# A change to a kernel

A Trainium2 kernel in raw Bass for eight cores. Each change is traced through the code before it is run; then its result is given, and at the end why.

## The inputs

From the reference program:

~~~python
kernel_name = 'mk_prb_d1_jaxref_1024_7b6613'
~~~

The reference program's inputs, by name, type and shape, before any split over the cores:

~~~text
L0_attn_x: float32 [16, 2048, 1024]
L0_attn_wq: float32 [1024, 1024]
L0_attn_wk: float32 [1024, 1024]
L0_attn_wv: float32 [1024, 1024]
L0_attn_wo: float32 [1024, 1024]
L0_attn_pope_bias: float32 [16, 64]
L0_ffn_cn_w1: float32 [1024, 1024]
L0_ffn_cn_b1: float32 [1024]
L0_ffn_cn_w2: float32 [1024, 512]
L0_ffn_cn_b2: float32 [512]
L0_ffn_cn_w3: float32 [512, 256]
L0_ffn_cn_b3: float32 [256]
L0_ffn_cn_w4: float32 [256, 1]
L0_ffn_cn_b4: float32 [1]
L0_ffn_gc_w1: float32 [1024, 512]
L0_ffn_gc_b1: float32 [512]
L0_ffn_gc_w2: float32 [512, 256]
L0_ffn_gc_b2: float32 [256]
L0_ffn_gc_w3: float32 [256, 1]
L0_ffn_gc_b3: float32 [1]
L0_ffn_adaptive_range: float32 [1]
~~~

## The kernel

This version passes the check below. Parts that the changes do not touch are left out, as marked.

~~~python
import numpy as np
import ml_dtypes
import concourse.bass as bass
import concourse.mybir as mybir
from concourse.bass_utils import run_bass_kernel_spmd
F32 = mybir.dt.float32
BF16 = mybir.dt.bfloat16
AF = mybir.ActivationFunctionType
ALU = mybir.AluOpType
AX = mybir.AxisListType
PI = float(np.pi)
S, BATCH, DM, NH = 2048, 2, 1024, 16
D = DM // NH
CK = DM // 128
NP = NH // 2
TB = S // 128
SQC = 1024
QT = 512
NCH = S // QT
VD = D + 2
VW = NP * VD
C_B1, C_B2, C_B3, C_GB1, C_GB2, C_B4, C_GB3, C_AR, C_POPE, N_SM = 0, 8, 12, 14, 18, 20, 21, 22, 23, 31
class Order:
    def __init__(self):
        self.stages = []
        self.uses = {}
        self.counts = {}
        self.index = {}
        self.place = {}
        self.w = 0
    def add(self, kind, *key, bank=None):
        self.counts[kind] = self.counts.get(kind, 0) + 1
        self.index[(kind,) + key] = self.counts[kind]
        if bank:
            self.uses[bank] = self.uses.get(bank, 0) + 1
            self.place[(kind,) + key] = (bank, self.uses[bank])
        self.stages.append((kind, key))
    def wbank(self):
        self.w += 1
        return f"w{self.w % 2}"
    def nth(self, kind, *key):
        return self.index[(kind,) + key]
    def at(self, kind, *key):
        return self.place[(kind,) + key]
def order_of_work():
    o = Order()
    def qk_unit(s, j, w, ch):
        got = [("qk", s, j, w, ch, c) for c in range(CK)]
        got.append(("qexp", s, j, w, ch))
        got.append(("ln1p", s, j, w, ch))
        if ch % 2:
            got.append(("rope", s, j, w, ch // 2))
        return got
    def v_unit(s, half, tb):
        return [("v", s, half, tb, c) for c in range(CK)] + [("vev", s, half, tb)]
    def put(st):
        first = st[0] in ("qk", "v") and st[-1] == 0
        o.add(*st, bank=o.wbank() if first else None)
    def pv(s, n, turns):
        j, i = n // 64, n % 64
        key = (s, j, i // 32, i // 16 % 2, i % 16)
        if i % 16 == 0:
            o.add("pvstart", *key[:4], bank="pv0")
            o.uses["pv1"] = o.uses.get("pv1", 0) + 1
        o.add("pv", *key)
        if i % 16 == 15:
            o.add("evac", *key[:4])
            if key[2]:
                turns.append((s, j, key[3]))
    def attention(s):
        turns = []
        def turn():
            o.add("otr", *turns.pop(0), bank=o.wbank())
        def turn_then_put(st):
            if turns and st[0] in ("qk", "v") and st[-1] == 0:
                turn()
            put(st)
        for j in range(NP):
            fills = []
            if j + 1 < NP:
                for u in range(8):
                    fills += qk_unit(s, j + 1, u // 4, u % 4)
                    if j < 4 and u % 2:
                        fills += v_unit(s, 1, 4 * j + u // 2)
            k = 0
            while k < len(fills):
                if fills[k][0] == "ln1p":
                    tail = [fills.pop(k)]
                    if k < len(fills) and fills[k][0] == "rope":
                        tail.append(fills.pop(k))
                    k = min(k + 2, len(fills))
                    fills[k:k] = tail
                    k += len(tail)
                else:
                    k += 1
            side = {}
            if j == 0:
                side.setdefault(0, []).append(("ld_wv", s, 1))
            if j + 2 < NP:
                side.setdefault(0, []).append(("ld_wqk", s, j + 2))
            if j == 0:
                side.setdefault(0, []).append(("ones1", s))
            if j + 1 < NP:
                for r, i in enumerate((9, 10, 11, 27)):
                    side.setdefault(i, []).append(("ktab", s, j + 1, r))
            if j == 1:
                for c, i in enumerate((12, 15, 29, 31, 45, 47, 60, 62)):
                    side.setdefault(i, []).append(("gcsum", s, c))
            if s == 0 and 2 <= j < 6:
                for b in range(4):
                    tb = 4 * (j - 2) + b
                    side.setdefault(0 + 16 * b, []).append(("ldu", tb, 0))
                    side.setdefault(12 + 16 * b, []).append(("stat", 1, tb))
            if s == 0 and j == 6:
                side.setdefault(10, []).append(("rstd", 1))
            if j == NP - 1:
                side.setdefault(0, []).extend([("ld_w1", s), ("ld_wo", s), ("ld_gw1", s)])
                side.setdefault(40, []).append(("gc1", s))
            mm = [k for k, st in enumerate(fills) if st[0] in ("qk", "v")]
            total, given, pos, held = len(mm), 0, 0, []
            for i in range(64):
                n = j * 64 + i
                o.add("score", s, j, i // 32, i // 16 % 2, i % 16)
                ahead = 0
                while i % 16 == 2 and ahead < 4 and given < total and n > 2:
                    if fills[pos][0] in ("qk", "v"):
                        given += 1
                        ahead += 1
                    turn_then_put(fills[pos])
                    pos += 1
                if n >= 2:
                    pv(s, n - 2, turns)
                for st in side.get(i, ()):
                    if st[0] == "ldu":
                        o.add(*st, bank=f"u{st[1] % 2}")
                    elif st[0] == "gc1":
                        o.add(*st, bank=o.wbank())
                    else:
                        o.add(*st)
                if j == NP - 1 and i % 16 == 6 and turns:
                    turn()
                target = min(total, -(-total * (i + 1) // 60))
                while given < target or (pos < len(fills) and fills[pos][0] not in ("qk", "v")):
                    if fills[pos][0] in ("qk", "v"):
                        given += 1
                    if fills[pos][0] == "rope" and i % 16 in (14, 15, 0):
                        held.append(fills[pos])
                    else:
                        turn_then_put(fills[pos])
                    pos += 1
                while held and i % 16 not in (14, 15, 0):
                    put(held.pop(0))
            for st in held + fills[pos:]:
                put(st)
        for n in (NP * 64 - 2, NP * 64 - 1):
            pv(s, n, turns)
    def lnorm(s, tb):
        o.add("lnorm", s, tb)
        o.add("lntr", s, tb, bank=f"s{tb % 2}")
    for s in range(BATCH):
        o.add("ld_wv", s, 0)
        o.add("ld_wqk", s, 0)
        if s:
            o.add("ld_wqk", s, 1)
        o.add("vones", s)
        if s == 0:
# ... lines 167 to 173 left out
            def value_unit(t):
                if values and values[0] < t:
                    for st in v_unit(s, 0, values.pop(0)):
                        put(st)
                    return True
# ... lines 179 to 237 left out
        def unit(kind, q, ob):
            o.add(kind, s, q, ob, bank=o.wbank())
# ... lines 240 to 253 left out
        def fill(units):
            for kind, *key in units:
                if kind == "wo":
                    tb, h = key
                    while h == 0 and tb - 2 in due:
                        flush()
                    o.add("wo", s, tb, h, bank=f"s{tb % 2}" if h == 0 else None)
                    if h:
                        due.append(tb)
                else:
                    unit(kind, *key)
        def norm(tb):
            if s == 0:
                o.add("lnorm", 1, tb)
                if tb + 1 < TB:
                    o.add("ldu", tb + 1, 1, bank="u0")
        def norm_out(tb):
            if s == 0:
                o.add("lntr", 1, tb, bank=f"s{tb % 2}")
        def wo(tb):
            return [("wo", tb, 0), ("wo", tb, 1)]
        def vu(kind, q, lo=0, hi=CK):
            return [(kind, q, ob) for ob in range(lo, hi)]
# ... lines 277 to 285 left out
            def take(n):
                got, pool[:] = pool[:n], pool[n:]
                return got
# ... lines 289 to 340 left out
def build_program():
    nc = bass.Bass("TRN2", target_bir_lowering=False)
    def inp(name, shape):
        return nc.dram_tensor(name, shape, F32, kind="ExternalInput").ap()
# ... lines 345 to 352 left out
    out_d = nc.dram_tensor("out", [BATCH, S, DM], F32, kind="ExternalOutput").ap()
# ... lines 354 to 359 left out
    A = nc.alloc_sbuf_tensor
# ... lines 361 to 373 left out
    cf = [[A(f"cf{p}_{n}", [128, 4], F32) for n in ("m", "al", "be", "m1", "m2", "s", "br", "nbr", "mr", "k1", "k2")] for p in range(2)]
    regions = {}
    top = 0
    for name, size in (("xn", 32), ("ai", 16), ("v0", 24), ("v1", 24), ("qk", 32), ("tab", 24), ("w", 16), ("pt", 6), ("pvs", 8), ("u", 8), ("ex", 8)):
        regions[name] = top
        top += size * 1024
    base, _ = nc.bump_sbuf(top)
    def R(name, region, at, width, dtype):
        return nc.alloc_sbuf_tensor_at(name, [128, width], dtype, offset=base + regions[region] + at)
    K = 1024
    xn = R("xn", "xn", 0, CK * S, BF16)
    ai = [R(f"ai{j}", "ai" if j < 4 else "v0", (j % 4) * 4 * K, S, BF16) for j in range(NP)]
    V = [R("V0", "v0", 0, TB * VW, BF16), R("V1", "v1", 0, TB * VW, BF16)]
    lx = [R(f"lx{i}", "v1", i * 4 * K, DM, F32) for i in range(6)]
    xt = [R(f"xt{i}", "v1", i * 8 * K, DM, F32) for i in range(2)]
    yt = [R(f"yt{i}", "v1", i * 8 * K + 4 * K, DM, F32) for i in range(2)]
    nw1 = R("nw1", "v1", 16 * K, 4 * DM, BF16)
    qe = [[R(f"qe{p}_{h}", "qk", p * 16 * K + h * 4 * K, S, BF16) for h in range(2)] for p in range(2)]
    ke = [[R(f"ke{p}_{h}", "qk", p * 16 * K + 8 * K + h * 4 * K, S, BF16) for h in range(2)] for p in range(2)]
    gw1 = R("gw1", "qk", 0, CK * 512, F32)
    h1 = [R("h1A", "v0", 16 * K, CK * QT, BF16), R("h1B", "qk", 0, CK * QT, BF16)]
    h2, h3 = R("h2", "qk", 8 * K, 4 * QT, BF16), R("h3", "qk", 12 * K, 2 * QT, BF16)
    tz = R("tz", "qk", 14 * K, QT, F32)
    ut_ = [R("ua", "qk", 16 * K, CK * QT, BF16), R("ub", "pvs", 0, CK * QT, BF16)]
    vt_ = [R("va", "qk", 24 * K, CK * QT, BF16), R("vb", "ex", 0, CK * QT, BF16)]
    mx = [R("mx0", "pt", 4 * K, 2 * QT, BF16), R("mx1", "u", 4 * K, 2 * QT, BF16)]
    alb = R("alb", "u", 6 * K, QT, BF16)
    Tc, Ts = R("Tc", "tab", 0, S, BF16), R("Ts", "tab", 4 * K, S, BF16)
    TcK, TsK = R("TcK", "tab", 8 * K, S, BF16), R("TsK", "tab", 12 * K, S, BF16)
    mag = [R(f"mag{i}", "tab", (16 + 2 * i) * K, 1024, BF16) for i in range(2)]
    etmp = R("etmp", "tab", 20 * K, 1024, F32)
    woT = R("woT", "tab", 0, CK * DM, BF16)
    w2t = R("w2t", "tab", 16 * K, CK * 512, BF16)
    wqk = [R(f"wqk{i}", "w", i * 4 * K, 2 * CK * 128, BF16) for i in range(2)]
    wvt = R("wvt", "w", 8 * K, CK * 512, BF16)
    w1t = R("w1t", "w", 0, CK * DM, BF16)
    pt = [R(f"pt{i}", "pt", i * 2 * K, SQC, BF16) for i in range(3)]
    xnb = [R(f"xnb{i}", "pt", i * 2 * K, DM, BF16) for i in range(2)]
    att = [R(f"att{i}", "pvs", i * 2 * K, SQC, BF16) for i in range(2)]
    rec = [R(f"rec{i}", "pvs", (4 + i) * K, TB // 2, F32) for i in range(2)]
    ut = [R(f"ut{i}", "u", i * 4 * K, DM, F32) for i in range(2)]
    ps_s = [nc.alloc_psum_tensor(f"ps_s{i}", [128, 1024], F32) for i in range(2)]
    ps_pv = [nc.alloc_psum_tensor(f"ps_pv{i}", [128, 512], F32) for i in range(2)]
    ps_w = [nc.alloc_psum_tensor(f"ps_w{i}", [128, 512], F32) for i in range(2)]
    o = order_of_work()
    nth, at = o.nth, o.at
    LAST = TB * 4 * NP
    names = ("tabs_ld ident_ld small_ld wsm_ld wv_ld wqk_ld0 wqk_ld1 w1_ld wo_ld w2_ld gw1_ld "
             "l0_ld l1_ld l2_ld l3_ld l4_ld l5_ld u0_ld u1_ld x0_ld x1_ld out0_st out1_st "
             "w0_full w0_free w1_full w1_free s0_full s0_free s1_full s1_free pv0_full pv0_free pv1_full pv1_free "
             "score_full exp_done pv_done qexp_done ln1p_done rope_done ktab_done ones_done "
             "eps_set ang_done trig_a trig_done bst_done mv_done rln_done rs_done lnorm_done "
             "rcp_done gcsum_done hg_done gtmp_done cA_done cB_done "
             "tz_done cb_done tzt_done ct_done mix_step mix_done mixg_done al_step negw_done coef_step coef_done y_done twist_done").split()
    sem = {n: nc.alloc_semaphore(n) for n in names}
    def pw(bank):
        return ps_w[int(bank[1])]
    def pe_program(pe):
        def free(bank, n):
            if n > 1:
                pe.wait_ge(sem[f"{bank}_free"], n - 1)
        pe.wait_ge(sem["ident_ld"], 16)
        for kind, key in o.stages:
            if kind == "lntr":
# ... lines 438 to 442 left out
                for c in range(CK):
                    mm = pe.transpose(dst[:, c * 128:(c + 1) * 128], xnb[tb % 2][:, c * 128:(c + 1) * 128], ident[:])
                mm.then_inc(sem[f"{bank}_full"], 1)
            elif kind == "v":
                s, half, tb, c = key
                bank, n = at("v", s, half, tb, 0)
                if c == 0:
                    if tb == 0:
                        pe.wait_ge(sem["wv_ld"], 16 * nth("ld_wv", s, half))
                    if half == 0:
                        b, k = at("lntr", s, tb)
                        pe.wait_ge(sem[f"{b}_free"], k)
                    free(bank, n)
                mm = pe.matmul(pw(bank)[:], xn[:, c * S + tb * 128:c * S + (tb + 1) * 128], wvt[:, c * 512:(c + 1) * 512],
                               start=(c == 0), stop=(c == CK - 1))
                if c == CK - 1:
                    mm.then_inc(sem[f"{bank}_full"], 1)
            elif kind == "qk":
                s, j, w, ch, c = key
                bank, n = at("qk", s, j, w, ch, 0)
                if c == 0:
                    pe.wait_ge(sem[f"wqk_ld{j % 2}"], 16 * (s * 4 + j // 2 + 1))
                    if j == 0:
                        for tb in (4 * ch + 2, 4 * ch + 3):
                            b, k = at("lntr", s, tb)
                            pe.wait_ge(sem[f"{b}_free"], k)
                    free(bank, n)
                mm = pe.matmul(pw(bank)[:], wqk[j % 2][:, (w * CK + c) * 128:(w * CK + c + 1) * 128],
                               xn[:, c * S + ch * 512:c * S + (ch + 1) * 512], start=(c == 0), stop=(c == CK - 1))
                if c == CK - 1:
                    mm.then_inc(sem[f"{bank}_full"], 1)
            elif kind == "score":
                s, j, hh, sq, blk = key
                n = nth("score", *key)
                if hh == 0 and blk == 0:
                    pe.wait_ge(sem["rope_done"], max(nth("rope", s, j, 1, 1), nth("rope", s, j, 0, sq)))
# ... lines 479 to 483 left out
                    pe.wait_ge(sem["exp_done"], n - 2)
# ... lines 485 to 488 left out
                mm.then_inc(sem["score_full"], 1)
# ... lines 490 to 492 left out
                pe.wait_ge(sem["exp_done"], n)
                if blk == 0 and hh == 0 and sq == 0 and j % 4 == 0:
                    pe.wait_ge(sem["ones_done"], 2 * s + 1 + j // 4)
# ... lines 496 to 511 left out
                    mm.then_inc(sem["pv_done"], 1)
# ... lines 513 to 582 left out
            elif kind == "f3":
                s, q, it, ob = key
                bank, n = at(kind, *key)
                if ob == 0:
                    for kk in (2, 3):
                        hb, hn = at("f2", s, q, it, kk)
                        pe.wait_ge(sem[f"{hb}_free"], hn)
                free(bank, n)
                for k in range(4):
                    mm = pe.matmul(pw(bank)[:], w3t[:, k * 256 + ob * 128:k * 256 + (ob + 1) * 128], h2[:, k * QT:(k + 1) * QT],
                                   start=(k == 0), stop=(k == 3))
                mm.then_inc(sem[f"{bank}_full"], 1)
            elif kind in ("f4b", "f4t"):
                s, q, it = key
                bank, n = at(kind, *key)
                for kk in range(2):
                    hb, hn = at("f3", s, q, it, kk)
                    pe.wait_ge(sem[f"{hb}_free"], hn)
                free(bank, n)
                if kind == "f4b":
                    for k in range(2):
                        mm = pe.matmul(ps_pv[0][:], w4r[:, k * 128:(k + 1) * 128], h3[:, k * QT:(k + 1) * QT], start=(k == 0), stop=(k == 1))
                else:
                    for b in range(4):
                        for k in range(2):
                            mm = pe.matmul(ps_pv[1][:, b:b + 1], h3[:, k * QT + b * 128:k * QT + (b + 1) * 128], w4r[:, k * 128:k * 128 + 1],
                                           start=(k == 0), stop=(k == 1))
                mm.then_inc(sem[f"{bank}_full"], 1)
            elif kind == "wo":
                s, tb, h = key
                bank, n = at("wo", s, tb, 0)
                if h == 0:
                    if tb == 0:
                        pe.wait_ge(sem["wo_ld"], 16 * (s + 1))
                        for sq in range(2):
                            b, k = at("otr", s, NP - 1, sq)
                            pe.wait_ge(sem[f"{b}_free"], k)
                    free(bank, n)
                for c in range(CK):
                    mm = pe.matmul(ps_s[tb % 2][:, h * 512:(h + 1) * 512], ai[c][:, tb * 128:(tb + 1) * 128],
                                   woT[:, c * DM + h * 512:c * DM + (h + 1) * 512], start=(c == 0), stop=(c == CK - 1))
                if h:
                    mm.then_inc(sem[f"{bank}_full"], 1)
    s_used, v_bank, pv1_off, gone = {}, {}, {}, {"s0": 0, "s1": 0}
    for kind, key in o.stages:
        if (kind,) + key in o.place:
            b, n = at(kind, *key)
            gone[b] = n
            if kind == "v":
                v_bank[key[:3]] = (b, n)
        if kind == "score" and key[1:] == (0, 0, 0, 0):
            s_used[(kind,) + key] = (gone["s0"], gone["s1"])
        if kind == "pvstart" and key[1:] == (0, 0, 0):
            pv1_off[key[0]] = gone.get("pv1", 0) + 1 - gone["pv0"]
    def act_program(act):
        act.wait_ge(sem["ang_done"], 2)
        act.activation(sinb[:], ang[:], AF.Sin, bias=epsc[:, 2:3], scale=1.0)
        act.activation(negb[:], ang[:], AF.Abs, bias=epsc[:, 2:3], scale=1.0).then_inc(sem["trig_a"], 1)
        act.wait_ge(sem["trig_a"], 1)
        act.activation(cosb[:], negb[:], AF.Sin, bias=epsc[:, 1:2], scale=-1.0).then_inc(sem["trig_a"], 1)
        n_rln = 0
        for kind, key in o.stages:
            if kind == "stat" and key[0] == 0 or kind == "rstd":
                if kind == "stat":
                    s, tb = key
                    lo, hi, need = tb, tb + 1, nth("stat", s, tb)
                else:
                    lo, hi, need = TB, 2 * TB, nth("stat", 1, TB - 1)
                act.wait_ge(sem["mv_done"], need)
                act.activation(rs[:, lo:hi], mv[:, 2 * lo + 1:2 * hi:2], AF.Ln, bias=epsc[:, 0:1], scale=1.0).then_inc(sem["rln_done"], 1)
                n_rln += 1
                act.wait_ge(sem["rln_done"], n_rln)
                act.activation(rs[:, lo:hi], rs[:, lo:hi], AF.Exp, bias=0.0, scale=-0.5).then_inc(sem["rs_done"], 1)
            elif kind == "lntr":
                s, tb = key
                bank, n = at(kind, *key)
                act.wait_ge(sem[f"{bank}_full"], n)
                src = ps_s[tb % 2].bitcast(BF16)[:, 0:CK * 128].rearrange("p (c t) -> p c t", c=CK)
                dst = xn[:].rearrange("p (c t) -> p c t", c=CK)[:, :, tb * 128:(tb + 1) * 128]
                act.copy(dst, src).then_inc(sem[f"{bank}_free"], 1)
            elif kind == "vev" and key[1] == 0:
                s, half, tb = key
                bank, n = at("v", s, half, tb, 0)
                act.wait_ge(sem[f"{bank}_full"], n)
                dst = V[0][:, tb * VW:(tb + 1) * VW].rearrange("p (h d) -> p h d", d=VD)[:, :, 0:D]
                act.copy(dst, pw(bank)[:].rearrange("p (h d) -> p h d", d=D)).then_inc(sem[f"{bank}_free"], 1)
            elif kind == "qexp":
                s, j, w, ch = key
                bank, n = at("qk", s, j, w, ch, 0)
                act.wait_ge(sem[f"{bank}_full"], n)
                if nth(kind, *key) > 2:
                    act.wait_ge(sem["ln1p_done"], nth(kind, *key) - 2)
                e = nth(kind, *key) % 2 * 512
                act.activation(etmp[:, e:e + 512], pw(bank)[:], AF.Exp, bias=0.0, scale=1.0).then_inc(sem[f"{bank}_free"], 1)
            elif kind == "ln1p":
                s, j, w, ch = key
                n = nth(kind, *key)
                bank, k = at("qk", s, j, w, ch, 0)
                act.wait_ge(sem[f"{bank}_free"], k)
                half = nth("rope", s, j, w, ch // 2)
                if half > 2:
                    act.wait_ge(sem["rope_done"], half - 2)
                e, to = nth(kind, *key) % 2 * 512, ch % 2 * 512
                act.activation(mag[half % 2][:, to:to + 512], etmp[:, e:e + 512], AF.Ln, bias=1.0, scale=1.0).then_inc(sem["ln1p_done"], 1)
            elif kind == "score":
                s, j, hh, sq, blk = key
                n = nth("score", *key)
                act.wait_ge(sem["score_full"], n)
                if n > 3:
                    pb, pn = (n - 4) // 16, (n - 4) % 16
                    if pn == 15:
                        act.wait_ge(sem["pv1_full"], pv1_uses[pb])
                    else:
                        act.wait_ge(sem["pv_done"], (n - 3) - (n - 3) // 16)
                act.activation(pt[(n - 1) % 3][:], ps_s[blk % 2][:], AF.Exp, bias=-8.0, scale=0.125).then_inc(sem["exp_done"], 1)
            elif kind == "gca":
                (s,) = key
                b, k = at("gc1", s)
                act.wait_ge(sem[f"{b}_free"], k)
                for ob in range(4):
                    g = act.activation(hg1[:, ob:ob + 1], hgp[:, ob:ob + 1], AF.Gelu, bias=sm[:, C_GB1 + ob:C_GB1 + ob + 1], scale=1.0 / S)
                g.then_inc(sem["hg_done"], 1)
            elif kind == "gcb":
                (s,) = key
                act.wait_ge(sem["pv1_full"], at("gc2", s)[1])
                act.activation(hg2[:, 0:1], ps_pv[1][:, 0:1], AF.Gelu, bias=sm[:, C_GB2:C_GB2 + 1], scale=1.0)
                act.activation(hg2[:, 1:2], ps_pv[1][:, 1:2], AF.Gelu, bias=sm[:, C_GB2 + 1:C_GB2 + 2], scale=1.0).then_inc(sem["pv1_free"], 1)
            elif kind == "gcc":
                (s,) = key
                act.wait_ge(sem["pv1_full"], at("gc3", s)[1])
                if s:
                    act.wait_ge(sem["cA_done"], s)
                act.activation(tgf[:], ps_pv[1][:, 0:1], AF.Tanh, bias=gtmp[:, 0:1], scale=0.5).then_inc(sem["pv1_free"], 1)
            elif kind == "u":
                s, q, ob = key
                bank, n = at(kind, *key)
                act.wait_ge(sem[f"{bank}_full"], n)
                act.activation(h1[q % 2][:, ob * QT:(ob + 1) * QT], pw(bank)[:], AF.Gelu, bias=sm[:, C_B1 + ob:C_B1 + ob + 1], scale=1.0)
                act.copy(ut_[q % 2][:, ob * QT:(ob + 1) * QT], pw(bank)[:]).then_inc(sem[f"{bank}_free"], 1)
            elif kind == "mix":
                s, q, it, g = key
# ... lines 724 to 726 left out
                for e in range(2):
                    ob = 2 * g + e
                    act.activation(h1[q % 2][:, ob * QT:(ob + 1) * QT], src[:, e * QT:(e + 1) * QT], AF.Gelu,
                                   bias=sm[:, C_B1 + ob:C_B1 + ob + 1], scale=1.0).then_inc(sem["mixg_done"], 1)
            elif kind in ("f2", "f3"):
                s, q, it, ob = key
                bank, n = at(kind, *key)
                dst, off = {"f2": (h2, C_B2), "f3": (h3, C_B3)}[kind]
                act.wait_ge(sem[f"{bank}_full"], n)
                act.activation(dst[:, ob * QT:(ob + 1) * QT], pw(bank)[:], AF.Gelu, bias=sm[:, off + ob:off + ob + 1], scale=1.0).then_inc(sem[f"{bank}_free"], 1)
            elif kind == "f4b":
                s, q, it = key
                bank, n = at(kind, *key)
                act.wait_ge(sem["pv0_full"], n)
                if nth(kind, *key) > 1:
                    act.wait_ge(sem["cb_done"], nth(kind, *key) - 1)
                act.activation(tz[:], ps_pv[0][:], AF.Tanh, bias=gtmp2[:], scale=0.5).then_inc(sem["pv0_free"], 1)
            elif kind == "f4t":
                s, q, it = key
                bank, n = at(kind, *key)
                act.wait_ge(sem["pv1_full"], n)
                if nth(kind, *key) > 2:
                    act.wait_ge(sem["ct_done"], nth(kind, *key) - 2)
                act.activation(tzt[q % 2][:], ps_pv[1][:, 0:4], AF.Tanh, bias=gtmp2[:], scale=0.5).then_inc(sem["pv1_free"], 1)
            elif kind == "fin1":
                s, tb = key
# ... lines 753 to 764 left out
    for kind, key in o.stages:
# ... lines 766 to 768 left out
    for kind, key in o.stages:
        if kind == "mix":
            mix_steps[key] = nth(kind, *key)
    def prev_chunk(s, q):
        return (s, q - 1) if q else (s - 1, NCH - 1)
    def dve_program(v):
# ... lines 775 to 785 left out
        for kind, key in o.stages:
# ... lines 787 to 792 left out
            elif kind == "ktab":
# ... lines 794 to 797 left out
                if r == 0:
                    if j == 0:
                        v.wait_ge(sem["tabs_ld"], 32 * (s + 1))
                    else:
                        v.wait_ge(sem["rope_done"], max(nth("rope", s, j - 1, w, 1) for w in range(2)))
                    v.tensor_scalar(TcK[:], Ts[:], msinb[:, j:j + 1], None, ALU.mult).then_inc(sem["ktab_done"], 1)
                elif r == 1:
                    v.tensor_scalar(TsK[:], Tc[:], sinb[:, j:j + 1], None, ALU.mult).then_inc(sem["ktab_done"], 1)
                elif r == 2:
                    v.wait_ge(sem["ktab_done"], n - 2)
                    v.scalar_tensor_tensor(TcK[:], Tc[:], cosb[:, j:j + 1], TcK[:], ALU.mult, ALU.add).then_inc(sem["ktab_done"], 1)
                else:
                    v.wait_ge(sem["ktab_done"], n - 2)
                    v.scalar_tensor_tensor(TsK[:], Ts[:], cosb[:, j:j + 1], TsK[:], ALU.mult, ALU.add).then_inc(sem["ktab_done"], 1)
            elif kind == "stat":
                s, tb = key
# ... lines 814 to 819 left out
                v.bn_stats(bst[n % 2][:, 0:6], src[:, 0:512])
                v.bn_stats(bst[n % 2][:, 6:12], src[:, 512:1024]).then_inc(sem["bst_done"], 1)
                v.wait_ge(sem["bst_done"], n)
                v.bn_aggr(mv[:, 2 * (s * TB + tb):2 * (s * TB + tb) + 2], bst[n % 2][:]).then_inc(sem["mv_done"], 1)
            elif kind == "lnorm":
# ... lines 825 to 832 left out
                    v.wait_ge(sem[f"{b}_ld"], 16 * c)
                if n > 2:
                    ps, ptb = divmod(n - 3, TB)
                    b, c = at("lntr", ps, ptb)
                    v.wait_ge(sem[f"{b}_full"], c)
                v.tensor_scalar(xnb[tb % 2][:], src[:], mv[:, 2 * k:2 * k + 1], rs[:, k:k + 1], ALU.subtract, ALU.mult).then_inc(sem["lnorm_done"], 1)
            elif kind == "vev" and key[1] == 1:
                s, half, tb = key
                bank, n = at("v", s, half, tb, 0)
                v.wait_ge(sem[f"{bank}_full"], n)
                dst = V[half][:, tb * VW:(tb + 1) * VW].rearrange("p (h d) -> p h d", d=VD)[:, :, 0:D]
                v.tensor_copy(dst, pw(bank)[:].rearrange("p (h d) -> p h d", d=D)).then_inc(sem[f"{bank}_free"], 1)
            elif kind == "rope":
                s, j, w, half = key
                n = nth(kind, *key)
                v.wait_ge(sem["ln1p_done"], nth("ln1p", s, j, w, 2 * half + 1))
                if w:
                    v.wait_ge(sem["ktab_done"], nth("ktab", s, j, 3))
                cs_, sn_ = (TcK, TsK) if w else (Tc, Ts)
                dst = (ke if w else qe)[j % 2]
                c0 = half * 1024
                for hh in range(2):
                    lo = hh * 64
                    v.tensor_mul(dst[hh][0:64, c0:c0 + 1024], mag[n % 2][lo:lo + 64, :], cs_[lo:lo + 64, c0:c0 + 1024])
                    op = v.tensor_mul(dst[hh][64:128, c0:c0 + 1024], mag[n % 2][lo:lo + 64, :], sn_[lo:lo + 64, c0:c0 + 1024])
                op.then_inc(sem["rope_done"], 1)
            elif kind == "evac":
                s, j, hh, sq = key
                n = nth(kind, *key)
                _, use = at("pvstart", *key)
                use = (use, use + pv1_off[s])
                for m in range(2):
                    v.wait_ge(sem[f"pv{m}_full"], use[m])
                    v.reciprocal(rec[n % 2][:, 4 * m:4 * m + 4], ps_pv[m][:, D:4 * (D + 1):D + 1]).then_inc(sem["rcp_done"], 1)
                if hh == 0 and (s, j) != (0, 0):
                    b, k = at("otr", *((s, j - 1) if j else (s - 1, NP - 1)), sq)
                    v.wait_ge(sem[f"{b}_full"], k)
                for m in range(2):
                    v.wait_ge(sem["rcp_done"], 2 * n - 1 + m)
                    r_ = rec[n % 2][:, 4 * m:4 * m + 4].unsqueeze(2).broadcast_to([128, 4, D])
                    dst = att[sq][:, m * 512:(m + 1) * 512].rearrange("p (t c) -> p t c", t=4)[:, :, hh * D:(hh + 1) * D]
                    src = ps_pv[m][:, 0:4 * (D + 1)].rearrange("p (t d) -> p t d", t=4)[:, :, 0:D]
                    v.tensor_mul(dst, src, r_).then_inc(sem[f"pv{m}_free"], 1)
            elif kind == "otr":
                s, j, sq = key
                bank, n = at(kind, *key)
                v.wait_ge(sem[f"{bank}_full"], n)
                v.tensor_copy(ai[j][:, sq * SQC:(sq + 1) * SQC], pw(bank).bitcast(BF16)[:]).then_inc(sem[f"{bank}_free"], 1)
            elif kind == "gcsum":
                s, c = key
                for tb in (TB - 2, TB - 1):
                    b, k = at("lntr", s, tb)
                    v.wait_ge(sem[f"{b}_free"], k)
                v.reduce_sum(gcv[:, c:c + 1], xn[:, c * S:(c + 1) * S], axis=AX.X).then_inc(sem["gcsum_done"], 1)
            elif kind == "gc1":
                (s,) = key
                bank, n = at(kind, *key)
                v.wait_ge(sem[f"{bank}_full"], n)
                v.tensor_copy(hgp[:], pw(bank)[:, 0:4]).then_inc(sem[f"{bank}_free"], 1)
            elif kind == "gcc":
                (s,) = key
# ... lines 894 to 930 left out
                    def step(op):
                        op.then_inc(sem["coef_step"], 1)
# ... lines 933 to 1006 left out
            elif kind == "fin2":
# ... lines 1008 to 1010 left out
                v.wait_ge(sem["twist_done"], nth("fin1", s, tb))
                v.wait_ge(sem[f"{bank}_full"], k)
                v.tensor_add(yt[i][:], ps_s[tb % 2][:], yt[i][:]).then_inc(sem[f"{bank}_free"], 1)
    def pool_program(pool):
        for kind, key in o.stages:
            if kind == "ld_wv":
                s, half = key
                if half:
                    b, n = at("v", s, 0, TB - 1, 0)
                    pool.wait_ge(sem[f"{b}_full"], n)
                elif s:
                    b, n = at("vv", s - 1, NCH - 1, CK - 1)
                    pool.wait_ge(sem[f"{b}_full"], n)
                else:
                    pool.wait_ge(sem["l0_ld"], 16)
                pool.dma_start(wvt[:], wv_d[half]).then_inc(sem["wv_ld"], 16)
            elif kind == "ld_wqk":
                s, j = key
                if j >= 2:
                    for w in range(2):
                        b, n = at("qk", s, j - 2, w, NCH - 1, 0)
                        pool.wait_ge(sem[f"{b}_full"], n)
                elif s:
                    b, n = at("vv", s - 1, NCH - 1, CK - 1)
                    pool.wait_ge(sem[f"{b}_full"], n)
                else:
                    pool.wait_ge(sem["lnorm_done"], 14 if j else 1)
                pool.dma_start(wqk[j % 2][:], wqk_d[j]).then_inc(sem[f"wqk_ld{j % 2}"], 16)
            elif kind == "vones":
                (s,) = key
                if s:
                    b, n = at("wo", s - 1, TB - 1, 0)
                    pool.wait_ge(sem[f"{b}_full"], n)
                pool.memset(V[0][:].rearrange("p (b d) -> p b d", d=VD)[:, :, D:D + 1], 1.0).then_inc(sem["ones_done"], 1)
            elif kind == "ld_small":
                pool.wait_ge(sem["lnorm_done"], TB)
                pool.dma_start(w3t[:], w3_d).then_inc(sem["wsm_ld"], 16)
                pool.dma_start(gw2t[:], g2_d).then_inc(sem["wsm_ld"], 16)
                pool.dma_start(w4r[:], w4_d).then_inc(sem["wsm_ld"], 16)
                pool.dma_start(gw3r[:], g3_d).then_inc(sem["wsm_ld"], 16)
            elif kind == "ones1":
                (s,) = key
                if s == 0:
                    pool.wait_ge(sem["lnorm_done"], TB)
                else:
                    for i in range(2):
                        pool.wait_ge(sem[f"out{i}_st"], 16 * at("ldx", s - 1, TB - 2 + i)[1])
                pool.memset(V[1][:].rearrange("p (b d) -> p b d", d=VD)[:, :, D:D + 1], 1.0).then_inc(sem["ones_done"], 1)
            elif kind == "ld_w1":
                (s,) = key
                b, n = at("qk", s, NP - 1, 1, NCH - 1, 0)
                pool.wait_ge(sem[f"{b}_full"], n)
                pool.dma_start(w1t[:], w1_d).then_inc(sem["w1_ld"], 16)
            elif kind == "ld_wo":
                (s,) = key
                pool.wait_ge(sem["rope_done"], nth("rope", s, NP - 1, 1, 1))
                pool.dma_start(w2t[:], w2_d).then_inc(sem["w2_ld"], 16)
                pool.dma_start(woT[:], wo_d).then_inc(sem["wo_ld"], 16)
    def sp_program(sp):
        for kind, key in o.stages:
            if kind == "ldx0":
                (tb,) = key
                b, n = at(kind, *key)
                if n > 1:
                    sp.wait_ge(sem["lnorm_done"], tb - 5)
                if tb == 1:
                    sp.dma_start(sm[:], sm_d).then_inc(sem["small_ld"], 16)
                    sp.dma_start(ident[:], ident_d).then_inc(sem["ident_ld"], 16)
                sp.dma_start(lx[tb % 6][:], x_d[0, tb * 128:(tb + 1) * 128, :]).then_inc(sem[f"{b}_ld"], 16)
            elif kind == "ld_tabs":
                (s,) = key
                if s:
                    b, n = at("wo", s - 1, TB - 1, 0)
                    sp.wait_ge(sem[f"{b}_full"], n)
                sp.dma_start(Tc[:], tc_d).then_inc(sem["tabs_ld"], 16)
                sp.dma_start(Ts[:], ts_d).then_inc(sem["tabs_ld"], 16)
            elif kind == "ldu":
                tb, again = key
                b, n = at(kind, *key)
                if again:
                    if tb:
                        sp.wait_ge(sem["lnorm_done"], nth("lnorm", 1, tb - 1))
                    else:
                        sp.wait_ge(sem["mv_done"], nth("stat", 1, TB - 1))
                elif tb >= 2:
                    sp.wait_ge(sem["mv_done"], nth("stat", 1, tb - 2))
                sp.dma_start(ut[0 if again else tb % 2][:], x_d[1, tb * 128:(tb + 1) * 128, :]).then_inc(sem[f"{b}_ld"], 16)
            elif kind == "ld_gw1":
                (s,) = key
                sp.wait_ge(sem["score_full"], nth("score", s, NP - 2, 1, 1, TB - 1))
                sp.dma_start(gw1[:], g1_d).then_inc(sem["gw1_ld"], 16)
            elif kind == "ldx":
                s, tb = key
                b, n = at(kind, *key)
                if tb < 2:
                    sp.wait_ge(sem["pv1_full"], pv1_uses[4 * NP * (s + 1) - 1])
                else:
                    sp.wait_ge(sem["twist_done"], nth("fin1", s, tb - 2))
                sp.dma_start(xt[tb % 2][:], x_d[s, tb * 128:(tb + 1) * 128, :]).then_inc(sem[f"{b}_ld"], 16)
            elif kind == "store":
                s, tb = key
                b, n = at("wo", s, tb, 0)
                sp.wait_ge(sem[f"{b}_free"], n)
                sp.dma_start(out_d[s, tb * 128:(tb + 1) * 128, :], yt[tb % 2][:]).then_inc(sem[f"out{tb % 2}_st"], 16)
        for i in range(2):
            sp.wait_ge(sem[f"out{i}_st"], 16 * o.uses[f"x{i}"])
# ... lines 1117 to 1123 left out
_NC_CACHE = {}
def _get_nc(S, BATCH):
    key = (S, BATCH)
    if key not in _NC_CACHE:
        _NC_CACHE[key] = build_program()
    return _NC_CACHE[key]
# ... lines 1130 to 1134 left out
    B_total, S, DM = x.shape
# ... lines 1136 to 1138 left out
    def f32(a):
        return np.ascontiguousarray(np.asarray(a, np.float32))
    def rows(w):
        w = f32(w)
        return f32(w.reshape(w.shape[0] // 128, 128, w.shape[1]).transpose(1, 0, 2).reshape(128, -1))
    def cols(b):
        return f32(b).reshape(-1, 128).T
# ... lines 1146 to 1173 left out
~~~

## The check

Each version is built for the chip and then run in the instruction-level simulator with its race detector on. The run must end, and the outputs must be finite and agree with the reference within bounds. A version can fail by a data race, a semaphore race, a deadlock, NaN or inf, wrong values, a read of memory that it has not written, or a refusal by the build. The simulator fills memory that was never written with NaN and refuses most reads of bytes that still belong to an earlier tile. The race detector takes semaphore waits and drains, with what follows from them, as order. Queue order serves between TensorE's matmuls and transposes, except in the row-tile case below; on another engine it does not order a compute instruction's write after an earlier compute instruction's read, whatever the distance. It also counts as data races, when nothing orders them, two engines on one PSUM bank and 32-partition quadrant, reads included; two matmuls from different row tiles of one tiling mode into one bank and quadrant; and two Pool instructions in which different Q7 cores both read or both write the same 16 partitions, the cores being counted from each operand's start partition. A wait on an engine's compute instruction covers its earlier compute instructions. Most reads of SBUF or PSUM bytes last written under another tensor's name are refused, padding included.

## Change 1, to the kernel above

~~~diff
--- before.py
+++ after.py
@@ -51,6 +51,8 @@
         if ch % 2:
             got.append(("rope", s, j, w, ch // 2))
         return got
+    def raw_unit(s, j, w, ch):
+        return [("qk", s, j, w, ch, c) for c in range(CK)] + [("qcp", s, j, w, ch)]
     def v_unit(s, half, tb):
         return [("v", s, half, tb, c) for c in range(CK)] + [("vev", s, half, tb)]
     def put(st):
@@ -75,24 +77,23 @@
             if turns and st[0] in ("qk", "v") and st[-1] == 0:
                 turn()
             put(st)
+        later = []
+        def soft(st, n):
+            if st[0] == "qcp":
+                _, s, j, w, ch = st
+                if ch == NCH - 1 or w == 0 and ch % 2:
+                    part = ch // 2 if w == 0 else 0
+                    later.append((n + 1, ("sexp", s, j, w, part)))
+                    later.append((n + 2, ("sln", s, j, w, part)))
+                    for half in (range(2) if w else (part,)):
+                        later.append((n + 5 + 3 * half * w, ("rope", s, j, w, half)))
         for j in range(NP):
             fills = []
             if j + 1 < NP:
                 for u in range(8):
-                    fills += qk_unit(s, j + 1, u // 4, u % 4)
+                    fills += raw_unit(s, j + 1, 1 - u // 4, u % 4)
                     if j < 4 and u % 2:
                         fills += v_unit(s, 1, 4 * j + u // 2)
-            k = 0
-            while k < len(fills):
-                if fills[k][0] == "ln1p":
-                    tail = [fills.pop(k)]
-                    if k < len(fills) and fills[k][0] == "rope":
-                        tail.append(fills.pop(k))
-                    k = min(k + 2, len(fills))
-                    fills[k:k] = tail
-                    k += len(tail)
-                else:
-                    k += 1
             side = {}
             if j == 0:
                 side.setdefault(0, []).append(("ld_wv", s, 1))
@@ -117,7 +118,7 @@
                 side.setdefault(0, []).extend([("ld_w1", s), ("ld_wo", s), ("ld_gw1", s)])
                 side.setdefault(40, []).append(("gc1", s))
             mm = [k for k, st in enumerate(fills) if st[0] in ("qk", "v")]
-            total, given, pos, held = len(mm), 0, 0, []
+            total, given, pos = len(mm), 0, 0
             for i in range(64):
                 n = j * 64 + i
                 o.add("score", s, j, i // 32, i // 16 % 2, i % 16)
@@ -127,6 +128,7 @@
                         given += 1
                         ahead += 1
                     turn_then_put(fills[pos])
+                    soft(fills[pos], n)
                     pos += 1
                 if n >= 2:
                     pv(s, n - 2, turns)
@@ -139,19 +141,17 @@
                         o.add(*st)
                 if j == NP - 1 and i % 16 == 6 and turns:
                     turn()
+                for st in [st for t, st in later if t <= n and (st[0] != "rope" or 1 <= i % 16 < 14)]:
+                    o.add(*st)
+                    later[:] = [e for e in later if e[1] != st]
                 target = min(total, -(-total * (i + 1) // 60))
                 while given < target or (pos < len(fills) and fills[pos][0] not in ("qk", "v")):
                     if fills[pos][0] in ("qk", "v"):
                         given += 1
-                    if fills[pos][0] == "rope" and i % 16 in (14, 15, 0):
-                        held.append(fills[pos])
-                    else:
-                        turn_then_put(fills[pos])
+                    turn_then_put(fills[pos])
+                    soft(fills[pos], n)
                     pos += 1
-                while held and i % 16 not in (14, 15, 0):
-                    put(held.pop(0))
-            for st in held + fills[pos:]:
-                put(st)
+            assert pos == len(fills)
         for n in (NP * 64 - 2, NP * 64 - 1):
             pv(s, n, turns)
     def lnorm(s, tb):
@@ -383,7 +383,7 @@
     K = 1024
     xn = R("xn", "xn", 0, CK * S, BF16)
     ai = [R(f"ai{j}", "ai" if j < 4 else "v0", (j % 4) * 4 * K, S, BF16) for j in range(NP)]
-    V = [R("V0", "v0", 0, TB * VW, BF16), R("V1", "v1", 0, TB * VW, BF16)]
+    V = [R("V0", "v0", 0, TB * VW, BF16), R("V1", "v1", 24 * K - 2 * TB * VW, TB * VW, BF16)]
     lx = [R(f"lx{i}", "v1", i * 4 * K, DM, F32) for i in range(6)]
     xt = [R(f"xt{i}", "v1", i * 8 * K, DM, F32) for i in range(2)]
     yt = [R(f"yt{i}", "v1", i * 8 * K + 4 * K, DM, F32) for i in range(2)]
@@ -398,9 +398,11 @@
     vt_ = [R("va", "qk", 24 * K, CK * QT, BF16), R("vb", "ex", 0, CK * QT, BF16)]
     mx = [R("mx0", "pt", 4 * K, 2 * QT, BF16), R("mx1", "u", 4 * K, 2 * QT, BF16)]
     alb = R("alb", "u", 6 * K, QT, BF16)
+    raw = [R("rawq", "ex", 0, S, F32), R("rawk", "v0", 2 * TB * VW, S, F32)]
     Tc, Ts = R("Tc", "tab", 0, S, BF16), R("Ts", "tab", 4 * K, S, BF16)
     TcK, TsK = R("TcK", "tab", 8 * K, S, BF16), R("TsK", "tab", 12 * K, S, BF16)
     mag = [R(f"mag{i}", "tab", (16 + 2 * i) * K, 1024, BF16) for i in range(2)]
+    magw = R("magw", "tab", 16 * K, S, BF16)
     etmp = R("etmp", "tab", 20 * K, 1024, F32)
     woT = R("woT", "tab", 0, CK * DM, BF16)
     w2t = R("w2t", "tab", 16 * K, CK * 512, BF16)
@@ -421,7 +423,7 @@
     names = ("tabs_ld ident_ld small_ld wsm_ld wv_ld wqk_ld0 wqk_ld1 w1_ld wo_ld w2_ld gw1_ld "
              "l0_ld l1_ld l2_ld l3_ld l4_ld l5_ld u0_ld u1_ld x0_ld x1_ld out0_st out1_st "
              "w0_full w0_free w1_full w1_free s0_full s0_free s1_full s1_free pv0_full pv0_free pv1_full pv1_free "
-             "score_full exp_done pv_done qexp_done ln1p_done rope_done ktab_done ones_done "
+             "sexp_done sln_done score_full exp_done pv_done qexp_done ln1p_done rope_done ktab_done ones_done "
              "eps_set ang_done trig_a trig_done bst_done mv_done rln_done rs_done lnorm_done "
              "rcp_done gcsum_done hg_done gtmp_done cA_done cB_done "
              "tz_done cb_done tzt_done ct_done mix_step mix_done mixg_done al_step negw_done coef_step coef_done y_done twist_done").split()
@@ -634,6 +636,10 @@
             s_used[(kind,) + key] = (gone["s0"], gone["s1"])
         if kind == "pvstart" and key[1:] == (0, 0, 0):
             pv1_off[key[0]] = gone.get("pv1", 0) + 1 - gone["pv0"]
+    def read_before(s, j, w, part):
+        if w == 0:
+            return [(s, j, 1, part)]
+        return [(s, j - 1, u, h) for u in range(2) for h in range(2)]
     def act_program(act):
         act.wait_ge(sem["ang_done"], 2)
         act.activation(sinb[:], ang[:], AF.Sin, bias=epsc[:, 2:3], scale=1.0)
@@ -680,8 +686,9 @@
                 bank, k = at("qk", s, j, w, ch, 0)
                 act.wait_ge(sem[f"{bank}_free"], k)
                 half = nth("rope", s, j, w, ch // 2)
-                if half > 2:
-                    act.wait_ge(sem["rope_done"], half - 2)
+                before = max(half - 2, min(nth("rope", s, 0, w, 0) for w in range(2)) - 1)
+                if before:
+                    act.wait_ge(sem["rope_done"], before)
                 e, to = nth(kind, *key) % 2 * 512, ch % 2 * 512
                 act.activation(mag[half % 2][:, to:to + 512], etmp[:, e:e + 512], AF.Ln, bias=1.0, scale=1.0).then_inc(sem["ln1p_done"], 1)
             elif kind == "score":
@@ -695,6 +702,19 @@
                     else:
                         act.wait_ge(sem["pv_done"], (n - 3) - (n - 3) // 16)
                 act.activation(pt[(n - 1) % 3][:], ps_s[blk % 2][:], AF.Exp, bias=-8.0, scale=0.125).then_inc(sem["exp_done"], 1)
+            elif kind == "sexp":
+                s, j, w, part = key
+                c0, c1 = (0, S) if w else (part * 1024, part * 1024 + 1024)
+                for ch in range(c0 // 512, c1 // 512):
+                    b, k = at("qk", s, j, w, ch, 0)
+                    act.wait_ge(sem[f"{b}_free"], k)
+                act.activation(raw[w][:, c0:c1], raw[w][:, c0:c1], AF.Exp, bias=0.0, scale=1.0).then_inc(sem["sexp_done"], 1)
+            elif kind == "sln":
+                s, j, w, part = key
+                c0, c1 = (0, S) if w else (part * 1024, part * 1024 + 1024)
+                act.wait_ge(sem["sexp_done"], nth("sexp", *key))
+                act.wait_ge(sem["rope_done"], max(nth("rope", *r) for r in read_before(s, j, w, part)))
+                act.activation(magw[:, c0:c1], raw[w][:, c0:c1], AF.Ln, bias=1.0, scale=1.0).then_inc(sem["sln_done"], 1)
             elif kind == "gca":
                 (s,) = key
                 b, k = at("gc1", s)
@@ -842,19 +862,30 @@
                 v.wait_ge(sem[f"{bank}_full"], n)
                 dst = V[half][:, tb * VW:(tb + 1) * VW].rearrange("p (h d) -> p h d", d=VD)[:, :, 0:D]
                 v.tensor_copy(dst, pw(bank)[:].rearrange("p (h d) -> p h d", d=D)).then_inc(sem[f"{bank}_free"], 1)
+            elif kind == "qcp":
+                s, j, w, ch = key
+                bank, n = at("qk", s, j, w, ch, 0)
+                v.wait_ge(sem[f"{bank}_full"], n)
+                if j > 1 or s and j:
+                    v.wait_ge(sem["sln_done"], nth("sln", *((s, j - 1) if j > 1 else (s - 1, NP - 1)), w, 0 if w else ch // 2))
+                v.tensor_copy(raw[w][:, ch * 512:(ch + 1) * 512], pw(bank)[:]).then_inc(sem[f"{bank}_free"], 1)
             elif kind == "rope":
                 s, j, w, half = key
                 n = nth(kind, *key)
-                v.wait_ge(sem["ln1p_done"], nth("ln1p", s, j, w, 2 * half + 1))
+                if j:
+                    v.wait_ge(sem["sln_done"], nth("sln", s, j, w, 0 if w else half))
+                else:
+                    v.wait_ge(sem["ln1p_done"], nth("ln1p", s, j, w, 2 * half + 1))
                 if w:
                     v.wait_ge(sem["ktab_done"], nth("ktab", s, j, 3))
                 cs_, sn_ = (TcK, TsK) if w else (Tc, Ts)
                 dst = (ke if w else qe)[j % 2]
                 c0 = half * 1024
+                src = mag[half] if j else mag[n % 2]
                 for hh in range(2):
                     lo = hh * 64
-                    v.tensor_mul(dst[hh][0:64, c0:c0 + 1024], mag[n % 2][lo:lo + 64, :], cs_[lo:lo + 64, c0:c0 + 1024])
-                    op = v.tensor_mul(dst[hh][64:128, c0:c0 + 1024], mag[n % 2][lo:lo + 64, :], sn_[lo:lo + 64, c0:c0 + 1024])
+                    v.tensor_mul(dst[hh][0:64, c0:c0 + 1024], src[lo:lo + 64, :], cs_[lo:lo + 64, c0:c0 + 1024])
+                    op = v.tensor_mul(dst[hh][64:128, c0:c0 + 1024], src[lo:lo + 64, :], sn_[lo:lo + 64, c0:c0 + 1024])
                 op.then_inc(sem["rope_done"], 1)
             elif kind == "evac":
                 s, j, hh, sq = key
@@ -1058,12 +1089,13 @@
                 pool.memset(V[1][:].rearrange("p (b d) -> p b d", d=VD)[:, :, D:D + 1], 1.0).then_inc(sem["ones_done"], 1)
             elif kind == "ld_w1":
                 (s,) = key
-                b, n = at("qk", s, NP - 1, 1, NCH - 1, 0)
-                pool.wait_ge(sem[f"{b}_full"], n)
+                for w in range(2):
+                    b, n = at("qk", s, NP - 1, w, NCH - 1, 0)
+                    pool.wait_ge(sem[f"{b}_full"], n)
                 pool.dma_start(w1t[:], w1_d).then_inc(sem["w1_ld"], 16)
             elif kind == "ld_wo":
                 (s,) = key
-                pool.wait_ge(sem["rope_done"], nth("rope", s, NP - 1, 1, 1))
+                pool.wait_ge(sem["rope_done"], nth("rope", s, NP - 1, 0, 1))
                 pool.dma_start(w2t[:], w2_d).then_inc(sem["w2_ld"], 16)
                 pool.dma_start(woT[:], wo_d).then_inc(sem["wo_ld"], 16)
     def sp_program(sp):
~~~

### Trace

1. Hunks in diff order.
- `raw_unit` emits eight `qk` stages and a `qcp`.
- `soft` and `later` schedule `sexp`, `sln` and `rope`; fills for j+1 run w=1 first, and the ln1p shuffle and `held` list go.
- `assert pos == len(fills)` replaces the tail put.
- V1 moves to v1 + 7680.
- New tensors: `rawq` (ex, 0), `rawk` (v0 + 16896), `magw` (tab, 16K).
- New semaphores: `sexp_done`, `sln_done`.
- `read_before` is added; the ln1p wait becomes `before`.
- ACT gains `sexp` and `sln`; DVE gains `qcp`; `rope` takes `src = mag[half] if j else mag[n % 2]`.
- Pool waits of `ld_w1` and `ld_wo` change.

2. Sizes. TB*VW = 16*8*66 = 8448 elements, which is 16896 bytes. V0 is v0 0..16896. `rawk` is 2048*4 = 8192 bytes, v0 16896..25088, so it runs 512 bytes into v1. V1 is v1 7680..24576, which ends exactly at the region's end. `rawk` therefore uses v1 0..512, below V1. `rawq` fills ex exactly. `top` is unchanged, so space is no issue.

3. What do `rawk` and the moved V1 collide with? h1A is v0 16384..24576, and lx0 and xt0 start at v1 0. In batch 0, lx0 was last read by lnorm 12; its transpose on PE waits on that, and qk matmuls come later on PE. DVE's `qcp` waits `{bank}_full`, so it is ordered. xt0's load waits the last `pv1_full`, which follows the scores of j=7, which follow the ropes, which follow the last `sln`. The h1A writes come after attention too. In batch 1, `qcp` waits on PE matmuls that follow the batch-0 f2 reads of h1A. The xt0 readers in fin1 are partly left out; fin2 waits `twist_done`, and no unordered reader is printed. V1 now covers lx5, but `ones1` waits `lnorm_done` of TB, and vev follows PE work behind those transposes. V1 also covers all of nw1, whose writer is left out. The old layout shared 512 bytes of block tb=15, which the final pv of j=7 reads, so no printed line shows a new gap.

4. Does the schedule finish? For j<4, total is 64+32 = 96 matmuls; at i=59 the target is ceil(96*60/60) = 96, so pos reaches the end, and the trailing `qcp` and `vev` are drained by the `or` clause. The assert holds. For j≥4 total is 64, likewise. For j=7 fills are empty.

5. Does a rope land too late? For j=0 the K unit ends at matmul 40, target reached at i=24 (ceil(96*25/60) = 40). `sexp` follows at n=25, `sln` at 26, K ropes at 29 and, for half 1, 32, which the `1 <= i % 16 < 14` test moves to 33. ktab r=3 is at i=27, before the K rope. The final Q chunk ends at about i=59: `sexp` 60, `sln` 61, rope at n=64, moved to i=1 of the next j. Scores with sq=1 begin at i=16, so that rope precedes them in DVE and PE order. Q part 0 (through ch 1) finishes before the next j begins. ktab r=0 for the next head is at i=9, after that last Q rope at i=1. `rope_done` therefore has no cycle here.

6. Can ACT and DVE wait on each other? `sln` of K at j waits all four ropes of j-1; the last was emitted at i=1 of the same pass, ahead of i=26. `sln` of Q part p waits rope (j,1,p), emitted around i=29 to 33, before Q part 0 at roughly i=45. `qcp` at j waits `sln` of j-1 at the same w and part, emitted one pass earlier. At j=1 in batch 0 the guard `j > 1 or s and j` is false, and no earlier user of raw exists. In batch 1, j=1 waits the `sln` of (0, 7). No cycle closes.

7. Are the raw accesses ordered? `qcp` increments `{bank}_free` after its copy; `sexp` waits that for each chunk it covers: four for w=1, two for a Q part. `sexp` is in place at equal addresses; `sln` waits `sexp_done` at its nth. The next `qcp` overwrites only after `sln_done`. For PSUM, DVE reads a bank only after full, and PE rewrites it only after free. No race.

8. Are magw rewrites ordered? K `sln` of j writes bytes tab 16K..20K after `rope_done` reaches the last rope of j-1. Q part p writes its half after K rope p has read it. ln1p in batch 1 waits `before`, at least all ropes ahead of the batch's first, so reads of mag are over. No race. The order is sound; the names remain to be checked.

9. Who last wrote, and under which name, the bytes that `rope` reads? Writer for j≥1: `act.activation(magw[:, c0:c1], raw[w][:, c0:c1], AF.Ln, ...)`. Reader: `src = mag[half] if j else mag[n % 2]`, then `v.tensor_mul(dst[hh][0:64, c0:c0 + 1024], src[lo:lo + 64, :], ...)`. `magw = R("magw", "tab", 16 * K, S, BF16)` covers 16K..20K; `mag[0]`, named mag0, is 16K..18K, and mag1 is 18K..20K. The addresses match: columns 0..1023 of bf16 are 2048 bytes, so the values are the right ones. But `R` allocates each as a separate tensor with its own name, and neither is a view of the other.

10. First occurrence: s=0, j=1, w=1. ln1p stages are issued only for j=0, writing mag0 and mag1. Then `sln` (0,1,1,0) writes all 2048 columns of magw. Rope (0,1,1,0) waits `sln_done` for just that write and reads mag0. Those bytes were last written as magw. The check says most reads of bytes last written under another tensor's name are refused. Does a line rewrite mag0 in between? The only mag writer is ln1p, and it does not run for j=1. So nothing closes this, and the ordering wait makes the read follow the magw write on every schedule.

11. Remaining places. `ld_w1` waits both w's last chunks, since Q is now last; PE completes in order. `ld_wo` waits rope (7,0,1), the last rope, before loading w2t over magw and woT over the tables: correct. The operands of `qcp` (one PSUM input, fp32 to SBUF) are legal for VectorE by the Trainium skill's PSUM page. `sexp` and `sln` are SBUF activations with immediate scale and bias.

12. Weighing: schedule, semaphores and sizes hold in the printed lines; the left-out fin1 and nw1 code shows no fault. The certain fault is the magw write read back through mag0 at the first rope of j=1. The forecast is a refused read of bytes that belong to another tensor, early in batch 0.

Verdict before the run: it reads memory that it has not written, or goes out of bounds (chance of passing: 6 in 100).

### Result

The version read memory that it had not written, or went out of bounds.

~~~text
RuntimeError: Attempt to read data for sbuf tensor mag0_92 (id: 111) accessed memory that's potentially conflicting with
  - magw_94 (line 382, 
~~~

## Trying a fix

Steps 9 and 10 already found it: a read of `mag0_92 (id: 111)` meets bytes held by `magw_94`, where `rope` takes `mag[half]` after `sln` wrote `magw`. The message is cut after `line 382`. The reader must name `magw` for every `j` above 0 and keep `mag` for `j == 0`.

~~~diff
--- before.py
+++ after.py
@@ -882,9 +882,10 @@
                 dst = (ke if w else qe)[j % 2]
                 c0 = half * 1024
-                src = mag[half] if j else mag[n % 2]
+                src = magw[:, c0:c0 + 1024] if j else mag[n % 2][:]
                 for hh in range(2):
                     lo = hh * 64
-                    v.tensor_mul(dst[hh][0:64, c0:c0 + 1024], src[lo:lo + 64, :], cs_[lo:lo + 64, c0:c0 + 1024])
-                    op = v.tensor_mul(dst[hh][64:128, c0:c0 + 1024], src[lo:lo + 64, :], sn_[lo:lo + 64, c0:c0 + 1024])
+                    mg = src[lo:lo + 64, :]
+                    v.tensor_mul(dst[hh][0:64, c0:c0 + 1024], mg, cs_[lo:lo + 64, c0:c0 + 1024])
+                    op = v.tensor_mul(dst[hh][64:128, c0:c0 + 1024], mg, sn_[lo:lo + 64, c0:c0 + 1024])
                 op.then_inc(sem["rope_done"], 1)
             elif kind == "evac":
~~~

Columns `c0` to `c0 + 1024` of `magw` are the bytes that `mag[half]` named, so values and semaphore counts stay the same, and the reader now names the tensor that `sln` wrote. In batch 1, `ln1p` rewrites `mag` before the `j == 0` ropes read it. No space is added. The remaining risk is a second fault hidden behind the first, likely where the moved `V1` meets left-out `nw1` code. The printed orders hold, so a pass is expected. Chance of passing: 82 in 100.

The patched version passed the check.

The run confirms that the order, the space and the values of the whole change hold once the reader says `magw`; no chip run of the patched version is shown. The patch only quiets the check: `magw[:, c0:c0 + 1024]` names the bytes of `mag[half]` under unchanged waits. It gives up nothing of the change. The line `mg = src[lo:lo + 64, :]` is a hoist that the cure does not need. The forecast's risk from left-out `nw1` code was a guess.

## Why change 1 failed

The deciding rule comes from the check's text: most reads of bytes last written under another tensor's name are refused. Before the change, `ln1p` wrote `mag` and `rope` read `mag`, so writer and reader shared a name for each `j`. By the code only the checker objects to the mixed names: the address, the values and the `sln_done` order were already right. No chip run is shown.

The trace in hindsight. The forecast was right; steps 9 and 10 decided it.

Step 5 is false for the passes j = 0 to 3 where it puts the end of the final Q chunk at about i=59. There a V unit follows that chunk, so it ends at matmul 88 of 96, which the target reaches at i=54, and its rope comes at i=59 of the same pass. Only the passes j = 4 to 6, with 64 matmuls, end it at i=59 and move the rope to i=1 of the next pass; step 6 repeats that i=1. The K side differs as well: in j = 4 to 6 it ends at matmul 32 and i=29, so its ropes come at i=34 and i=37 and not at 29 and 33. Step 6 pairs those 29 to 33 with Q part 0 at about i=45, which fits only j = 4 to 6; in j = 0 to 3 that part ends at i=39 and its `sln` is at i=41, still after the K ropes. The conclusion of no cycle stands.

The patched version keeps the new schedule, `rawk` and the moved `V1`, so the doubts of steps 3 to 8 did not fail the check. Step 3 leaned on left-out `fin1` and the `nw1` writer.

To carry over. When a change adds a second tensor name over existing SBUF bytes, follow each reader to the last writer and compare names as well as addresses and waits, since this check refuses most reads through the other name even where the data is right.
